# Output-buffer reuse ordering in the node-update pipeline, and peeled first trips in the fallback edge path

A Trainium2 kernel in raw Bass, reviewed for correctness before it was run.

## The reference

~~~python
import numpy as np
import jax
import jax.numpy as jnp
def _softmax(x, axis=-1):
    return jax.nn.softmax(x, axis=axis)
def _gelu(x):
    return jax.nn.gelu(x, approximate=True)
def _silu(x):
    return jax.nn.silu(x)
def _sigmoid(x):
    return jax.nn.sigmoid(x)
def _layernorm(x, axis=-1, eps=1e-05):
    m = jnp.mean(x, axis=axis, keepdims=True)
    v = jnp.var(x, axis=axis, keepdims=True)
    return (x - m) / jnp.sqrt(v + eps)
def _scatter_add(tgt, idx, src, axis=0):
    return tgt.at[idx].add(src)
def _segment_sum(src, seg, n):
    return jax.ops.segment_sum(src, seg, n)
kernel_name = 'mk_gnn_preln_d1_gnn_r8_69c336'
def setup_inputs(seed: int=0):
    np.random.seed(seed)
    _w = jnp.asarray
    def _rec_inputs():
        import jax
        import jax.numpy as jnp
        _gk = jax.random.key(seed)
        x = -0.0003713 + 1 * jax.random.normal(jax.random.fold_in(_gk, 1), (12500, 128), jnp.float32)
        _s = jax.random.randint(jax.random.fold_in(_gk, 2), (100000,), 0, 12500, jnp.int32)
        _d = jax.random.randint(jax.random.fold_in(_gk, 3), (100000,), 0, 12500, jnp.int32)
        _loop = jnp.arange(12500, dtype=jnp.int32)
        src = jnp.concatenate([_s, _d, _loop])
        dst = jnp.concatenate([_d, _s, _loop])
        _o = jnp.argsort(dst, stable=True)
        src = src[_o]
        dst = dst[_o]
        return (x, src, dst)
    x, src, dst = _rec_inputs()
    def _L0_gnn_setup():
        import jax, jax.numpy as jnp
        import numpy as np
        N = 12500
        E = 100000
        IN = 128
        OUT = 128
        def layer_norm(x, g, b, eps=1e-05):
            m = x.mean(-1, keepdims=True)
            v = jnp.mean((x - m) ** 2, axis=-1, keepdims=True)
            return (x - m) * jax.lax.rsqrt(v + eps) * g + b
        key = jax.random.key(seed)
        ks = jax.random.split(key, 8)
        s = 1.0 / np.sqrt(IN)
        x = jax.random.normal(ks[0], (N, IN), jnp.float32)
        edge_index = jax.random.randint(ks[1], (2, E), 0, N)
        batch = jnp.zeros((N,), jnp.int32)
        W1a = jax.random.normal(ks[2], (IN, IN), jnp.float32) * s
        W1b = jax.random.normal(ks[3], (IN, IN), jnp.float32) * s
        ln1_g = jnp.ones((IN,), jnp.float32)
        ln1_b = jnp.zeros((IN,), jnp.float32)
        ln2_g = jnp.ones((IN,), jnp.float32)
        ln2_b = jnp.zeros((IN,), jnp.float32)
        w = jnp.ones((IN,), jnp.float32)
        W2a = jax.random.normal(ks[4], (IN, 2 * IN), jnp.float32) * (1.0 / np.sqrt(2 * IN))
        W2b = jax.random.normal(ks[5], (OUT, IN), jnp.float32) * s
        return {'x': x, 'edge_index': edge_index, 'batch': batch, 'W1a': W1a, 'W1b': W1b, 'ln1_g': ln1_g, 'ln1_b': ln1_b, 'w': w, 'ln2_g': ln2_g, 'ln2_b': ln2_b, 'W2a': W2a, 'W2b': W2b}
    _L0_gnn_all = _L0_gnn_setup()
    _L0_gnn_in = {k: v for k, v in _L0_gnn_all.items() if k in ('W1a', 'W1b', 'ln1_g', 'ln1_b', 'w', 'ln2_g', 'ln2_b', 'W2a', 'W2b')}
    del _L0_gnn_all
    return {'x': x, 'src': src, 'dst': dst, 'L0_gnn_W1a': _L0_gnn_in['W1a'], 'L0_gnn_W1b': _L0_gnn_in['W1b'], 'L0_gnn_ln1_g': _L0_gnn_in['ln1_g'], 'L0_gnn_ln1_b': _L0_gnn_in['ln1_b'], 'L0_gnn_w': _L0_gnn_in['w'], 'L0_gnn_ln2_g': _L0_gnn_in['ln2_g'], 'L0_gnn_ln2_b': _L0_gnn_in['ln2_b'], 'L0_gnn_W2a': _L0_gnn_in['W2a'], 'L0_gnn_W2b': _L0_gnn_in['W2b']}
def reference(x, src, dst, L0_gnn_W1a, L0_gnn_W1b, L0_gnn_ln1_g, L0_gnn_ln1_b, L0_gnn_w, L0_gnn_ln2_g, L0_gnn_ln2_b, L0_gnn_W2a, L0_gnn_W2b):
    import jax
    import jax.numpy as jnp
    def _L0_gnn_ref(x, edge_index, batch, W1a, W1b, ln1_g, ln1_b, w, ln2_g, ln2_b, W2a, W2b):
        import jax, jax.numpy as jnp
        import numpy as np
        N = 12500
        E = 100000
        IN = 128
        OUT = 128
        def layer_norm(x, g, b, eps=1e-05):
            m = x.mean(-1, keepdims=True)
            v = jnp.mean((x - m) ** 2, axis=-1, keepdims=True)
            return (x - m) * jax.lax.rsqrt(v + eps) * g + b
        n = x.shape[0]
        row, col = (edge_index[0], edge_index[1])
        msg = x[row]
        msg = jax.nn.relu(msg @ W1a.T) @ W1b.T
        sums = jax.ops.segment_sum(msg, col, num_segments=n)
        cnt = jax.ops.segment_sum(jnp.ones((msg.shape[0], 1), msg.dtype), col, num_segments=n)
        agg = sums / jnp.maximum(cnt, 1.0)
        agg = layer_norm(agg, ln1_g, ln1_b)
        fx = layer_norm(x + (x - agg) * w, ln2_g, ln2_b)
        out = jnp.concatenate([fx, agg], axis=1)
        return jax.nn.relu(out @ W2a.T) @ W2b.T
    edge_index = jnp.stack([src, dst])
    batch0 = jnp.zeros((12500,), jnp.int32)
    h = jnp.maximum(_layernorm(x, axis=-1), 0.0)
    x = x + _L0_gnn_ref(h, edge_index, batch0, L0_gnn_W1a, L0_gnn_W1b, L0_gnn_ln1_g, L0_gnn_ln1_b, L0_gnn_w, L0_gnn_ln2_g, L0_gnn_ln2_b, L0_gnn_W2a, L0_gnn_W2b)
    return x
_drawn_inputs = setup_inputs
def setup_inputs(seed=0):
    import zlib
    import numpy as np
    out = dict(_drawn_inputs(seed))
    spreads = {'L0_gnn_ln1_g': (1.0, 0.2),
     'L0_gnn_ln1_b': (0.0, 0.1),
     'L0_gnn_w': (1.0, 0.2),
     'L0_gnn_ln2_g': (1.0, 0.2),
     'L0_gnn_ln2_b': (0.0, 0.1)}
    factors = {}
    for name, (base, spread) in spreads.items():
        noise = np.random.default_rng([zlib.crc32(name.encode()), seed]).standard_normal(out[name].shape)
        drawn = base * np.exp(spread * noise) if base else spread * noise
        out[name] = jnp.asarray(drawn.astype(out[name].dtype))
    for name, factor in factors.items():
        out[name] = (out[name] * factor).astype(out[name].dtype)
    return out
~~~

## The kernel before

This version passed the check below.

~~~python
from contextlib import ExitStack
import concourse.bass as bass
from concourse import mybir
F32 = mybir.dt.float32
I32 = mybir.dt.int32
ALU = mybir.AluOpType
ACT = mybir.ActivationFunctionType
AX = mybir.AxisListType
ds = bass.ds
P = 128
EPS = 1e-5
WIN = 64
BATCH = 7
CHUNKS = ((0, 6), (6, 6), (12, 5))
def gnn_kernel(nc, x, src, dst, W1a, W1b, ln1_g, ln1_b, w, ln2_g, ln2_b, W2a, W2b, out):
    N, D = x.shape
    E, = src.shape
    NT = -(-N // P)
    NPAD = NT * P
    LAST = N - (NT - 1) * P
    ET = -(-E // P)
    TPG = sum(n for _, n in CHUNKS)
    NG = -(-ET // TPG)
    NC = len(CHUNKS)
    EB = -(-ET // P)
    NB = NT // BATCH
    FULL = E // P
    TAIL = E - FULL * P
    ACC = NPAD + P
    assert D == P and NT % BATCH == 0 and NB % 2 == 0 and NG == NT and NG % 2 == 0
    assert CHUNKS[-1][0] + CHUNKS[-1][1] == TPG and N + WIN <= ACC
    table = nc.dram_tensor("messages", [NPAD, D], F32, kind="Internal").ap()
    hT_dram = nc.dram_tensor("h_transposed", [P, NPAD], F32, kind="Internal").ap()
    with ExitStack() as ctx:
        def sb(name, shape, dt=F32):
            return ctx.enter_context(nc.sbuf_tensor(name, shape, dt))
        def sem(name):
            return ctx.enter_context(nc.semaphore(name))
        src_raw = sb("src_raw", [P, EB, P], I32)
        dst_raw = sb("dst_raw", [P, EB, P], I32)
        src_f = sb("src_f", [P, EB, P])
        dst_f = sb("dst_f", [P, EB, P])
        idx = sb("idx", [P, (NG + 1) * TPG], I32)
        dst_t = sb("dst_t", [P, NG * TPG])
        key = sb("key", [P, (NG + 1) * TPG])
        base_b = sb("base_b", [P, NG, NC])
        base_i = sb("base_i", [1, NG * NC], I32)
        least = sb("least", [P, NG])
        slack = sb("slack", [P, NG, NC])
        bad = sb("bad", [P, 4])
        flag_i = sb("flag_i", [1, 1], I32)
        ident = sb("ident", [P, P])
        ones = sb("ones", [P, P])
        win = sb("win", [P, WIN])
        eps = sb("eps", [P, 1])
        w_nat = sb("w_nat", [P, 5, P])
        w_T = sb("w_T", [P, 5, P])
        vec = sb("vec", [P, 5])
        vec2 = sb("vec2", [P, 2])
        diag_h = sb("diag_h", [P, P])
        diag_a = sb("diag_a", [P, P])
        xb = sb("xb", [P, 2, BATCH, D])
        hTb = sb("hTb", [P, 2, BATCH * P])
        st1 = sb("st1", [P, 2, BATCH, 6])
        mean2, apart, spread, apart2, var1 = (sb(n, [P, 2, BATCH]) for n in ("mean2", "apart", "spread", "apart2", "var1"))
        sd1 = sb("sd1", [P, 2, BATCH])
        rs1 = sb("rs1", [P, 2, BATCH])
        nm1 = sb("nm1", [P, 2, BATCH])
        acc = sb("acc", [P, ACC])
        cnt = sb("cnt", [1, ACC])
        idx_now = sb("idx_now", [P, 2, TPG], I32)
        gat = sb("gat", [P, 2, TPG, D])
        early = gat[:, :, :, :].rearrange("p q k d -> p (q k) d")
        hb = early[:, 0:2 * BATCH, :].rearrange("p (q k) d -> p q k d", q=2)
        rb = early[:, 2 * BATCH:4 * BATCH, :].rearrange("p (q k) d -> p q k d", q=2)
        hot = sb("hot", [P, 2, TPG, WIN])
        xn = sb("xn", [P, 2, D])
        hn = sb("hn", [P, 2, P])
        sum_now = sb("sum_now", [P, P])
        cnt_now = sb("cnt_now", [1, P])
        st2 = sb("st2", [P, 6])
        mv2 = sb("mv2", [P, 2])
        small = sb("small", [P, 8])
        z1 = sb("z1", [P, D])
        aT = sb("aT", [P, P])
        st3 = sb("st3", [P, 6])
        mv3 = sb("mv3", [P, 2])
        z2 = sb("z2", [P, D])
        fT = sb("fT", [P, P])
        hid = sb("hid", [P, P])
        res = sb("res", [P, 2, D])
        drow = sb("drow", [1, P], I32)
        gT = sb("gT", [P, P])
        ps = ctx.enter_context(nc.psum_tensor("ps", [P, 8, 512], F32))
        flat = ps[:, :, :].rearrange("p b c -> p (b c)")
        psT = [flat[:, 0:BATCH * P], flat[:, 1024:1024 + BATCH * P]]
        psR = [flat[:, 2048:2048 + BATCH * P], flat[:, 3072:3072 + BATCH * P]]
        psS = [ps[:, 0, 0:NC * WIN], ps[:, 1, 0:NC * WIN]]
        psC = [ps[0:1, 2, 0:NC * WIN], ps[0:1, 3, 0:NC * WIN]]
        pRaw, pCnt, pZ1 = ps[:, 4, 0:D], ps[:, 4, 128:129], ps[:, 4, 256:384]
        pY, pZ2 = ps[:, 5, 0:D], ps[:, 5, 256:384]
        pHid, pOut = ps[:, 6, 0:P], ps[:, 7, 0:D]
        src_pad, dst_pad = sem("src_pad"), sem("dst_pad")
        src_in, dst_in = sem("src_in"), sem("dst_in")
        w_in, vec_in = sem("w_in"), sem("vec_in")
        consts = sem("consts")
        src_cast, dst_cast = sem("src_cast"), sem("dst_cast")
        src_turned, dst_turned = sem("src_turned"), sem("dst_turned")
        idx_zero = sem("idx_zero")
        idx_set, dst_set = sem("idx_set"), sem("dst_set")
        base_sent = sem("base_sent")
        prep = sem("prep")
        bad_set, bad_summed, flag_set = sem("bad_set"), sem("bad_summed"), sem("flag_set")
        w_turned, w_set = sem("w_turned"), sem("w_set")
        vec_set, diag_set = sem("vec_set"), sem("diag_set")
        acc_zero = sem("acc_zero")
        x_in = [sem("x_in0"), sem("x_in1")]
        m_stats, m_joined, m_var, m_std, m_rstd, m_norm = (sem(n) for n in ("m_stats", "m_joined", "m_var", "m_std", "m_rstd", "m_norm"))
        m_h, m_hT, m_hTs, m_r, m_relu = (sem(n) for n in ("m_h", "m_hT", "m_hTs", "m_r", "m_relu"))
        r_out = [sem("r_out0"), sem("r_out1")]
        h_out = [sem("h_out0"), sem("h_out1")]
        idx_ready = sem("idx_ready")
        got = [[sem(f"got{q}_{k}") for k in range(TPG)] for q in range(2)]
        gathers_begun = sem("gathers_begun")
        hot_ready = sem("hot_ready")
        tile_used = sem("tile_used")
        group_used = sem("group_used")
        group_summed = sem("group_summed")
        sums_done, cnts_done = sem("sums_done"), sem("cnts_done")
        xn_in, hn_in = [sem("xn_in0"), sem("xn_in1")], [sem("hn_in0"), sem("hn_in1")]
        u_sums = sem("u_sums")
        u_raw, u_small, u_var, u_std, u_scale, u_z1, u_z1T, u_aT, u_y = (
            sem(n) for n in ("u_raw", "u_small", "u_var", "u_std", "u_scale", "u_z1", "u_z1T", "u_aT", "u_y"))
        u_var2, u_std2, u_scale2, u_z2, u_z2T, u_fT, u_hid, u_hids, u_o, u_res = (
            sem(n) for n in ("u_var2", "u_std2", "u_scale2", "u_z2", "u_z2T", "u_fT", "u_hid", "u_hids", "u_o", "u_res"))
        res_out = [sem("res_out0"), sem("res_out1")]
        g_idx, g_row, g_got, g_turned, g_copied, g_sum, g_cnt = (
            sem(n) for n in ("g_idx", "g_row", "g_got", "g_turned", "g_copied", "g_sum", "g_cnt"))
        vectors = (ln1_g, ln1_b, w, ln2_g, ln2_b)
        weights = (W1a, W1b, W2b, W2a[:, 0:D], W2a[:, D:2 * D])
        W1aT, W1bT, W2bT, W2fT, W2gT = (w_T[:, i, :] for i in range(5))
        block = ctx.enter_context(nc.Block())
        @block.sync
        def _(sp):
            for a, raw, pad, came in ((src, src_raw, src_pad, src_in), (dst, dst_raw, dst_pad, dst_in)):
                full = (EB - 1) * P
                sp.dma_start(raw[:, 0:EB - 1, :],
                             a[0:full * P].rearrange("(b p e) -> p b e", p=P, e=P)).then_inc(came, 16)
                sp.wait_ge(pad, 1)
                sp.dma_start(raw[0:FULL - full, EB - 1, :],
                             a[full * P:FULL * P].rearrange("(p e) -> p e", e=P)).then_inc(came, 16)
                sp.dma_start(raw[FULL - full:FULL - full + 1, EB - 1, 0:TAIL],
                             a[FULL * P:E].rearrange("(p e) -> p e", p=1)).then_inc(came, 16)
            def load_x(i, q, wait):
                if wait:
                    sp.wait_ge(m_h, 2 * i + q - 1)
                sp.dma_start(xb[:, q, :, :], x[ds((2 * i + q) * BATCH * P, BATCH * P), :]
                             .rearrange("(t p) d -> p t d", p=P)).then_inc(x_in[q], 16)
            def store_batch(i, q):
                b = 2 * i + q
                sp.wait_ge(m_hTs, b + 1)
                sp.dma_start(hT_dram[:, ds(b * BATCH * P, BATCH * P)], hTb[:, q, :]).then_inc(h_out[q], 16)
                sp.wait_ge(m_relu, b + 1)
                sp.dma_start(table[ds(b * BATCH * P, BATCH * P), :].rearrange("(t p) d -> p t d", p=P),
                             rb[:, q, :, :]).then_inc(r_out[q], 16)
            load_x(0, 0, False)
            load_x(0, 1, False)
            for k, m in enumerate(weights):
                sp.dma_start(w_nat[:, k, :], m).then_inc(w_in, 16)
            for k, v in enumerate(vectors):
                sp.dma_start(vec[:, k:k + 1], v.rearrange("(p o) -> p o", o=1)).then_inc(vec_in, 16)
            with sp.Fori(0, NB // 2 - 2) as i:
                for q in range(2):
                    load_x(i + 1, q, True)
                    store_batch(i, q)
            i = NB // 2 - 2
            load_x(i + 1, 0, True)
            store_batch(i, 0)
            sp.wait_ge(m_h, NB - 2)
            first = (NB - 1) * BATCH * P
            sp.dma_start(xb[:, 1, 0:BATCH - 1, :], x[first:(NT - 1) * P, :]
                         .rearrange("(t p) d -> p t d", p=P)).then_inc(x_in[1], 16)
            sp.dma_start(xb[0:LAST, 1, BATCH - 1, :], x[(NT - 1) * P:N, :]).then_inc(x_in[1], 16)
            store_batch(i, 1)
            store_batch(i + 1, 0)
            store_batch(i + 1, 1)
            for q in range(2):
                sp.wait_ge(h_out[q], 16 * (NB // 2))
            def load_tile(t, q, last=False):
                rows = LAST if last else P
                sp.dma_start(xn[0:rows, q, :], x[ds(t * P, rows), :]).then_inc(xn_in[q], 16)
                sp.dma_start(hn[:, q, :], hT_dram[:, ds(t * P, P)]).then_inc(hn_in[q], 16)
            def store_tile(t, q, last=False):
                rows = LAST if last else P
                sp.wait_ge(u_res, t + 1)
                sp.dma_start(out[ds(t * P, rows), :], res[0:rows, q, :]).then_inc(res_out[q], 16)
            sp.wait_ge(flag_set, 1)
            flag = sp.value_load(flag_i[0:1, 0:1], min_val=0, max_val=1)
            with sp.If(flag != 0):
                sp.dma_start(drow[:, :], dst[0:P].rearrange("(o e) -> o e", o=1)).then_inc(g_row, 16)
                with sp.Fori(1, FULL) as j:
                    sp.wait_ge(g_sum, j)
                    sp.dma_start(drow[:, :], dst[ds(j * P, P)].rearrange("(o e) -> o e", o=1)).then_inc(g_row, 16)
                sp.wait_ge(g_sum, FULL)
                sp.dma_start(drow[:, 0:TAIL], dst[FULL * P:E].rearrange("(o e) -> o e", o=1)).then_inc(g_row, 16)
            load_tile(0, 0)
            load_tile(1, 1)
            with sp.Fori(0, NT // 2 - 2) as i:
                for q in range(2):
                    store_tile(2 * i + q, q)
                    load_tile(2 * i + q + 2, q)
            for t in range(NT - 4, NT):
                store_tile(t, t % 2, last=t == NT - 1)
                if t + 2 < NT:
                    load_tile(t + 2, t % 2, last=t + 2 == NT - 1)
            for q in range(2):
                sp.wait_ge(res_out[q], 16 * (NT // 2))
        @block.gpsimd
        def _(pool):
            nc.gpsimd.memset(src_raw[:, EB - 1, :], 0).then_inc(src_pad, 1)
            nc.gpsimd.memset(dst_raw[:, EB - 1, :], N).then_inc(dst_pad, 1)
            nc.gpsimd.memset(ident[:, :], 0.0).then_inc(consts, 1)
            pool.wait_ge(consts, 1)
            nc.gpsimd.affine_select(out=ident[:, :], in_=ident[:, :], compare_op=ALU.not_equal, fill=1.0, base=0,
                                    pattern=[[-1, P]], channel_multiplier=1).then_inc(consts, 1)
            nc.gpsimd.memset(ones[:, :], 1.0).then_inc(consts, 1)
            nc.gpsimd.memset(eps[:, :], EPS).then_inc(consts, 1)
            nc.gpsimd.iota(win[:, :], pattern=[[1, WIN]], base=0, channel_multiplier=0,
                           allow_small_or_imprecise_dtypes=True).then_inc(consts, 1)
            nc.gpsimd.iota(least[:, :], pattern=[[P, NG]], base=-P, channel_multiplier=0,
                           allow_small_or_imprecise_dtypes=True).then_inc(consts, 1)
            nc.gpsimd.memset(idx[:, EB * P:], 0).then_inc(consts, 1)
            nc.gpsimd.memset(dst_t[:, EB * P:], float(N)).then_inc(consts, 1)
            nc.gpsimd.memset(key[:, NG * TPG:], 0.0).then_inc(consts, 1)
            nc.gpsimd.memset(acc[:, :], 0.0).then_inc(acc_zero, 1)
            nc.gpsimd.memset(cnt[:, :], 0.0).then_inc(acc_zero, 1)
            pool.wait_ge(flag_set, 1)
            for q in range(2):
                pool.wait_ge(r_out[q], 16 * (NB // 2))
            flag = pool.value_load(flag_i[0:1, 0:1], min_val=0, max_val=1)
            def gather(q, k, index):
                return nc.gpsimd.indirect_dma_start(
                    out=gat[:, q, k, :], out_offset=None, in_=table,
                    in_offset=bass.IndirectOffsetOnAxis(ap=index, axis=0))
            def gather_group(i, q, first):
                pool.wait_ge(idx_ready, 2 * i + q + 1)
                if not first:
                    pool.wait_ge(group_used, 2 * i + q - 1)
                pool.sem_inc(gathers_begun, 1)
                for k in range(TPG):
                    gather(q, k, idx_now[:, q, k:k + 1]).then_inc(got[q][k], 16)
            with pool.If(flag == 0):
                for q in range(2):
                    gather_group(0, q, True)
                with pool.Fori(1, NG // 2) as i:
                    for q in range(2):
                        gather_group(i, q, False)
            with pool.Else():
                with pool.Fori(0, ET) as j:
                    pool.wait_ge(g_idx, j + 1)
                    pool.wait_ge(g_turned, j)
                    pool.sem_inc(gathers_begun, 1)
                    gather(0, 0, idx_now[:, 0, 0:1]).then_inc(g_got, 16)
        @block.tensor
        def _(pe):
            pe.wait_ge(consts, 9)
            for n, (f, cast, turned, free) in enumerate(((src_f, src_cast, src_turned, None),
                                                         (dst_f, dst_cast, dst_turned, idx_set))):
                pe.wait_ge(cast, 1)
                if free is not None:
                    pe.wait_ge(free, 1)
                for b in range(EB):
                    last = nc.tensor.transpose(flat[:, b * P:(b + 1) * P], f[:, b, :], ident[:, :])
                last.then_inc(turned, 1)
            pe.wait_ge(w_in, 16 * len(weights))
            for k in range(len(weights)):
                last = nc.tensor.transpose(flat[:, 2048 + k * P:2048 + (k + 1) * P], w_nat[:, k, :], ident[:, :])
            last.then_inc(w_turned, 1)
            pe.wait_ge(dst_set, 1)
            for c, (first, _) in enumerate(CHUNKS):
                last = nc.tensor.matmul(ps[:, 6, c * NG:(c + 1) * NG], ones[0:1, :],
                                        dst_t[0:1, first:NG * TPG:TPG], start=True, stop=True)
            last.then_inc(base_sent, 1)
            pe.wait_ge(bad_set, 1)
            nc.tensor.matmul(ps[0:1, 7, 0:1], ones[:, 0:1], bad[:, 3:4], start=True, stop=True).then_inc(bad_summed, 1)
            pe.wait_ge(w_set, 1)
            pe.wait_ge(flag_set, 1)
            def turn_h(i, q):
                b = 2 * i + q
                pe.wait_ge(m_h, b + 1)
                if not (isinstance(i, int) and b < 2):
                    pe.wait_ge(m_hTs, b - 1)
                for k in range(BATCH):
                    last = nc.tensor.transpose(psT[q][:, k * P:(k + 1) * P], hb[:, q, k, :], ident[:, :])
                last.then_inc(m_hT, 1)
            def multiply_h(i, q):
                b = 2 * i + q
                pe.wait_ge(m_hTs, b + 1)
                if not (isinstance(i, int) and b < 2):
                    pe.wait_ge(m_relu, b - 1)
                for k in range(BATCH):
                    last = nc.tensor.matmul(psR[q][:, k * P:(k + 1) * P], hTb[:, q, k * P:(k + 1) * P], W1aT,
                                            start=True, stop=True)
                last.then_inc(m_r, 1)
            for q in range(2):
                turn_h(0, q)
                multiply_h(0, q)
            with pe.Fori(1, NB // 2) as i:
                for q in range(2):
                    turn_h(i, q)
                    multiply_h(i, q)
            pe.wait_ge(m_relu, NB)
            pe.wait_ge(diag_set, 2)
            pe.wait_ge(acc_zero, 2)
            def raw(t, q):
                pe.wait_ge(u_sums, 2 * t + 2)
                nc.tensor.matmul(pRaw, sum_now[:, :], W1bT, start=True, stop=True)
                nc.tensor.matmul(pCnt, cnt_now[:, :], ones[0:1, 0:1], start=True, stop=True).then_inc(u_raw, 1)
            def turn_agg(t, q):
                pe.wait_ge(u_z1, t + 1)
                nc.tensor.transpose(pZ1, z1[:, :], ident[:, :]).then_inc(u_z1T, 1)
            def mix(t, q, i):
                pe.wait_ge(u_aT, t + 1)
                pe.wait_ge(hn_in[q], 16 * (i + 1))
                nc.tensor.matmul(pY, hn[:, q, :], diag_h[:, :], start=True, stop=False)
                nc.tensor.matmul(pY, aT[:, :], diag_a[:, :], start=False, stop=True).then_inc(u_y, 1)
            def turn_fx(t, q):
                pe.wait_ge(u_z2, t + 1)
                nc.tensor.transpose(pZ2, z2[:, :], ident[:, :]).then_inc(u_z2T, 1)
            def hidden(t, q):
                pe.wait_ge(u_fT, t + 1)
                nc.tensor.matmul(pHid, W2fT, fT[:, :], start=True, stop=False)
                nc.tensor.matmul(pHid, W2gT, aT[:, :], start=False, stop=True).then_inc(u_hid, 1)
            def project(t, q):
                pe.wait_ge(u_hids, t + 1)
                nc.tensor.matmul(pOut, hid[:, :], W2bT, start=True, stop=True).then_inc(u_o, 1)
            def step(k, i, q):
                t = 2 * i + q
                if k == 0:
                    raw(t, q)
                if k == 2:
                    turn_agg(t, q)
                if k == 5:
                    mix(t, q, i)
                if k == 8:
                    turn_fx(t, q)
                if k == 11:
                    hidden(t, q)
                if k == 14:
                    project(t, q)
            def group(i, q, first):
                g = 2 * i + q
                pe.wait_ge(hot_ready, g + 1)
                if not first:
                    pe.wait_ge(sums_done, NC * (g - 1))
                    pe.wait_ge(cnts_done, NC * (g - 1))
                for c, (k0, n) in enumerate(CHUNKS):
                    for k in range(k0, k0 + n):
                        pe.wait_ge(got[q][k], 16 * (i + 1))
                        nc.tensor.matmul(psS[q][:, c * WIN:(c + 1) * WIN], gat[:, q, k, :], hot[:, q, k, :],
                                         start=k == k0, stop=k == k0 + n - 1)
                        last = nc.tensor.matmul(psC[q][:, c * WIN:(c + 1) * WIN], ones[:, 0:1], hot[:, q, k, :],
                                                start=k == k0, stop=k == k0 + n - 1)
                        if k == TPG - 1:
                            last.then_inc(group_used, 1)
                        if not first:
                            step(k, i - 1, q)
            flag = pe.value_load(flag_i[0:1, 0:1], min_val=0, max_val=1)
            with pe.If(flag == 0):
                for q in range(2):
                    group(0, q, True)
                with pe.Fori(1, NG // 2) as i:
                    for q in range(2):
                        group(i, q, False)
                for q in range(2):
                    for k in range(TPG):
                        step(k, NT // 2 - 1, q)
            with pe.Else():
                with pe.Fori(0, ET) as j:
                    pe.wait_ge(g_got, 16 * (j + 1))
                    pe.wait_ge(g_copied, j)
                    nc.tensor.transpose(ps[:, 0, 0:P], gat[:, 0, 0, :], ident[:, :]).then_inc(g_turned, 1)
                with pe.Fori(0, NT // 2) as i:
                    for q in range(2):
                        for k in range(TPG):
                            step(k, i, q)
        @block.scalar
        def _(act):
            act.wait_ge(consts, 9)
            def std(i, q):
                b = 2 * i + q
                act.wait_ge(m_var, b + 1)
                nc.scalar.activation(sd1[:, q, :], var1[:, q, :], ACT.Sqrt, bias=eps[:, 0:1]).then_inc(m_std, 1)
            def normalise(i, q):
                b = 2 * i + q
                act.wait_ge(m_norm, b + 1)
                if not (isinstance(i, int) and b < 2):
                    act.wait_ge(m_hT, b - 1)
                for k in range(BATCH):
                    last = nc.scalar.activation(hb[:, q, k, :], xb[:, q, k, :], ACT.Relu,
                                                scale=rs1[:, q, k:k + 1], bias=nm1[:, q, k:k + 1])
                last.then_inc(m_h, 1)
            def relu(i, q):
                b = 2 * i + q
                act.wait_ge(m_r, b + 1)
                if not (isinstance(i, int) and b < 2):
                    act.wait_ge(r_out[q], 16 * i)
                nc.scalar.activation(rb[:, q, :, :].rearrange("p t d -> p (t d)"), psR[q], ACT.Relu).then_inc(m_relu, 1)
            std(0, 0)
            normalise(0, 0)
            std(0, 1)
            normalise(0, 1)
            relu(0, 0)
            std(1, 0)
            normalise(1, 0)
            relu(0, 1)
            with act.Fori(1, NB // 2 - 1) as i:
                std(i, 1)
                normalise(i, 1)
                relu(i, 0)
                std(i + 1, 0)
                normalise(i + 1, 0)
                relu(i, 1)
            i = NB // 2 - 1
            std(i, 1)
            normalise(i, 1)
            relu(i, 0)
            relu(i, 1)
            act.wait_ge(vec_in, 16 * len(vectors))
            with act.Fori(0, NT) as t:
                act.wait_ge(u_small, 3 * t + 3)
                nc.scalar.activation(small[:, 3:4], small[:, 2:3], ACT.Sqrt).then_inc(u_std, 1)
                act.wait_ge(u_z1T, t + 1)
                nc.scalar.activation(aT[:, :], pZ1, ACT.Identity, scale=vec[:, 0:1], bias=vec[:, 1:2]).then_inc(u_aT, 1)
                act.wait_ge(u_var2, t + 1)
                nc.scalar.activation(small[:, 5:6], mv3[:, 1:2], ACT.Sqrt, bias=eps[:, 0:1]).then_inc(u_std2, 1)
                act.wait_ge(u_z2T, t + 1)
                nc.scalar.activation(fT[:, :], pZ2, ACT.Identity, scale=vec[:, 3:4], bias=vec[:, 4:5]).then_inc(u_fT, 1)
                act.wait_ge(u_hid, t + 1)
                nc.scalar.activation(hid[:, :], pHid, ACT.Relu).then_inc(u_hids, 1)
        @block.vector
        def _(dve):
            dve.wait_ge(consts, 9)
            dve.wait_ge(src_in, 48)
            nc.vector.tensor_copy(src_f[:, :, :], src_raw[:, :, :]).then_inc(src_cast, 1)
            dve.wait_ge(dst_in, 48)
            nc.vector.tensor_copy(dst_f[:, :, :], dst_raw[:, :, :]).then_inc(dst_cast, 1)
            dve.wait_ge(src_turned, 1)
            nc.vector.tensor_copy(idx[:, 0:EB * P], flat[:, 0:EB * P]).then_inc(idx_set, 1)
            dve.wait_ge(dst_turned, 1)
            nc.vector.tensor_copy(dst_t[:, 0:EB * P], flat[:, 0:EB * P]).then_inc(dst_set, 1)
            dve.wait_ge(w_turned, 1)
            nc.vector.tensor_copy(w_T[:, :, :].rearrange("p k d -> p (k d)"),
                                  flat[:, 2048:2048 + 5 * P]).then_inc(w_set, 1)
            dve.wait_ge(vec_in, 16 * len(vectors))
            nc.vector.tensor_scalar(vec2[:, 0:1], vec[:, 2:3], 1.0, None, ALU.add).then_inc(vec_set, 1)
            nc.vector.tensor_scalar(vec2[:, 1:2], vec[:, 2:3], -1.0, None, ALU.mult).then_inc(vec_set, 1)
            dve.wait_ge(vec_set, 2)
            nc.vector.tensor_scalar(diag_h[:, :], ident[:, :], vec2[:, 0:1], None, ALU.mult).then_inc(diag_set, 1)
            nc.vector.tensor_scalar(diag_a[:, :], ident[:, :], vec2[:, 1:2], None, ALU.mult).then_inc(diag_set, 1)
            dve.wait_ge(base_sent, 1)
            nc.vector.tensor_copy(base_b[:, :, :].rearrange("p g c -> p c g"),
                                  ps[:, 6, 0:NC * NG].rearrange("p (c g) -> p c g", c=NC)).then_inc(prep, 1)
            dve.wait_ge(prep, 1)
            dve.wait_ge(dst_set, 1)
            nc.vector.tensor_copy(base_i[:, :], base_b[0:1, :, :].rearrange("p g c -> p (g c)")).then_inc(prep, 1)
            by_group = lambda a: a[:, 0:NG * TPG].rearrange("p (g k) -> p g k", k=TPG)
            for c, (k0, n) in enumerate(CHUNKS):
                nc.vector.tensor_tensor(by_group(key)[:, :, k0:k0 + n], by_group(dst_t)[:, :, k0:k0 + n],
                                        base_b[:, :, c:c + 1].broadcast_to([P, NG, n]), ALU.subtract).then_inc(prep, 1)
            nc.vector.tensor_tensor(slack[:, :, :], base_b[:, :, :],
                                    least[:, :].unsqueeze(2).broadcast_to([P, NG, NC]), ALU.subtract).then_inc(prep, 1)
            dve.wait_ge(prep, 6)
            nc.vector.tensor_reduce(bad[:, 0:1], key[:, 0:NG * TPG], AX.X, ALU.max).then_inc(prep, 1)
            nc.vector.tensor_reduce(bad[:, 1:2], key[:, 0:NG * TPG], AX.X, ALU.min).then_inc(prep, 1)
            nc.vector.tensor_reduce(bad[:, 2:3], slack[:, :, :], AX.XY, ALU.min).then_inc(prep, 1)
            dve.wait_ge(prep, 9)
            nc.vector.tensor_scalar(bad[:, 3:4], bad[:, 0:1], float(WIN), None, ALU.is_ge).then_inc(prep, 1)
            for m in (1, 2):
                dve.wait_ge(prep, 9 + m)
                last = nc.vector.scalar_tensor_tensor(out=bad[:, 3:4], in0=bad[:, m:m + 1], scalar=0.0,
                                                      in1=bad[:, 3:4], op0=ALU.is_lt, op1=ALU.add)
                last.then_inc(prep if m == 1 else bad_set, 1)
            dve.wait_ge(bad_summed, 1)
            nc.vector.tensor_scalar(flag_i[:, :], ps[0:1, 7, 0:1], 1.0, None, ALU.min).then_inc(flag_set, 1)
            def stats(i, q, extra=0):
                b = 2 * i + q
                dve.wait_ge(x_in[q], 16 * (i + 1) + extra)
                for k in range(BATCH):
                    last = nc.vector.bn_stats(st1[:, q, k, :], xb[:, q, k, :])
                last.then_inc(m_stats, 1)
                dve.wait_ge(m_stats, b + 1)
                ev, od = st1[:, q, :, 0:3], st1[:, q, :, 3:6]
                nc.vector.tensor_tensor(mean2[:, q, :], ev[:, :, 1], od[:, :, 1], ALU.add)
                nc.vector.tensor_tensor(apart[:, q, :], ev[:, :, 1], od[:, :, 1], ALU.subtract)
                nc.vector.tensor_tensor(spread[:, q, :], ev[:, :, 2], od[:, :, 2], ALU.add).then_inc(m_joined, 1)
                dve.wait_ge(m_joined, 2 * b + 1)
                nc.vector.scalar_tensor_tensor(out=apart2[:, q, :], in0=apart[:, q, :], scalar=0.25, in1=apart[:, q, :],
                                               op0=ALU.mult, op1=ALU.mult).then_inc(m_joined, 1)
                dve.wait_ge(m_joined, 2 * b + 2)
                nc.vector.scalar_tensor_tensor(out=var1[:, q, :], in0=spread[:, q, :], scalar=1.0 / D, in1=apart2[:, q, :],
                                               op0=ALU.mult, op1=ALU.add).then_inc(m_var, 1)
                dve.wait_ge(m_std, b + 1)
                if not (isinstance(i, int) and b < 2):
                    dve.wait_ge(m_h, b - 1)
                nc.vector.reciprocal(rs1[:, q, :], sd1[:, q, :]).then_inc(m_rstd, 1)
                dve.wait_ge(m_rstd, b + 1)
                nc.vector.scalar_tensor_tensor(out=nm1[:, q, :], in0=mean2[:, q, :], scalar=-0.5, in1=rs1[:, q, :],
                                               op0=ALU.mult, op1=ALU.mult).then_inc(m_norm, 1)
            def keep_h(i, q):
                b = 2 * i + q
                dve.wait_ge(m_hT, b + 1)
                if not (isinstance(i, int) and b < 2):
                    dve.wait_ge(h_out[q], 16 * i)
                    dve.wait_ge(m_r, b - 1)
                nc.vector.tensor_copy(hTb[:, q, :], psT[q]).then_inc(m_hTs, 1)
            stats(0, 0)
            stats(0, 1)
            keep_h(0, 0)
            stats(1, 0)
            keep_h(0, 1)
            with dve.Fori(1, NB // 2 - 1) as i:
                stats(i, 1)
                keep_h(i, 0)
                stats(i + 1, 0)
                keep_h(i, 1)
            i = NB // 2 - 1
            stats(i, 1, extra=16)
            keep_h(i, 0)
            keep_h(i, 1)
            def ready_group(i, q, first):
                g = 2 * i + q
                if not first:
                    dve.wait_ge(group_used, g - 1)
                nc.vector.tensor_copy(idx_now[:, q, :], idx[:, ds(g * TPG, TPG)]).then_inc(idx_ready, 1)
                nc.vector.tensor_tensor(hot[:, q, :, :], win[:, :].unsqueeze(1).broadcast_to([P, TPG, WIN]),
                                        key[:, ds(g * TPG, TPG)].unsqueeze(2).broadcast_to([P, TPG, WIN]),
                                        ALU.is_equal).then_inc(hot_ready, 1)
            def add_group(i, q):
                g = 2 * i + q
                dve.wait_ge(group_used, g + 1)
                for c in range(NC):
                    at = dve.value_load(base_i[0:1, ds(g * NC + c, 1)], min_val=0, max_val=N)
                    dve.wait_ge(sums_done, g * NC + c)
                    nc.vector.tensor_tensor(acc[:, ds(at, WIN)], acc[:, ds(at, WIN)],
                                            psS[q][:, c * WIN:(c + 1) * WIN], ALU.add).then_inc(sums_done, 1)
                    dve.wait_ge(cnts_done, g * NC + c)
                    nc.vector.tensor_tensor(cnt[:, ds(at, WIN)], cnt[:, ds(at, WIN)],
                                            psC[q][:, c * WIN:(c + 1) * WIN], ALU.add).then_inc(cnts_done, 1)
            def update(i, q):
                t = 2 * i + q
                nc.vector.tensor_copy(sum_now[:, :], acc[:, ds(t * P, P)]).then_inc(u_sums, 1)
                nc.vector.tensor_copy(cnt_now[:, :], cnt[:, ds(t * P, P)]).then_inc(u_sums, 1)
                dve.wait_ge(u_raw, t + 1)
                nc.vector.bn_stats(st2[:, :], pRaw)
                nc.vector.tensor_scalar(small[:, 0:1], pCnt, 1.0, None, ALU.max).then_inc(u_small, 1)
                dve.wait_ge(u_small, 3 * t + 1)
                nc.vector.scalar_tensor_tensor(out=small[:, 1:2], in0=small[:, 0:1], scalar=EPS, in1=small[:, 0:1],
                                               op0=ALU.mult, op1=ALU.mult).then_inc(u_small, 1)
                dve.drain()
                nc.vector.bn_aggr(mv2[:, :], st2[:, :]).then_inc(u_var, 1)
                dve.wait_ge(u_small, 3 * t + 2)
                dve.wait_ge(u_var, t + 1)
                nc.vector.tensor_tensor(small[:, 2:3], small[:, 1:2], mv2[:, 1:2], ALU.add).then_inc(u_small, 1)
                dve.wait_ge(u_std, t + 1)
                nc.vector.reciprocal(small[:, 4:5], small[:, 3:4]).then_inc(u_scale, 1)
                dve.wait_ge(u_scale, t + 1)
                nc.vector.tensor_scalar(z1[:, :], pRaw, mv2[:, 0:1], small[:, 4:5],
                                        ALU.subtract, ALU.mult).then_inc(u_z1, 1)
                dve.wait_ge(u_y, t + 1)
                nc.vector.bn_stats(st3[:, :], pY)
                dve.drain()
                nc.vector.bn_aggr(mv3[:, :], st3[:, :]).then_inc(u_var2, 1)
                dve.wait_ge(u_std2, t + 1)
                nc.vector.reciprocal(small[:, 6:7], small[:, 5:6]).then_inc(u_scale2, 1)
                dve.wait_ge(u_scale2, t + 1)
                dve.wait_ge(u_var2, t + 1)
                nc.vector.tensor_scalar(z2[:, :], pY, mv3[:, 0:1], small[:, 6:7],
                                        ALU.subtract, ALU.mult).then_inc(u_z2, 1)
                dve.wait_ge(u_o, t + 1)
                dve.wait_ge(xn_in[q], 16 * (i + 1))
                if not (isinstance(i, int) and i < 1):
                    dve.wait_ge(res_out[q], 16 * i)
                nc.vector.tensor_tensor(res[:, q, :], pOut, xn[:, q, :], ALU.add).then_inc(u_res, 1)
            dve.wait_ge(acc_zero, 2)
            flag = dve.value_load(flag_i[0:1, 0:1], min_val=0, max_val=1)
            with dve.If(flag == 0):
                ready_group(0, 0, True)
                ready_group(0, 1, True)
                add_group(0, 0)
                ready_group(1, 0, False)
                add_group(0, 1)
                with dve.Fori(1, NG // 2) as i:
                    for q in range(2):
                        ready_group(i + q, 1 - q, False)
                        dve.wait_ge(sums_done, NC * (2 * i + q))
                        dve.wait_ge(cnts_done, NC * (2 * i + q))
                        update(i - 1, q)
                        add_group(i, q)
                dve.wait_ge(sums_done, NC * NG)
                dve.wait_ge(cnts_done, NC * NG)
                for q in range(2):
                    update(NT // 2 - 1, q)
            with dve.Else():
                def add_edges(j, n):
                    dve.wait_ge(g_row, 16 * (j + 1))
                    dve.wait_ge(g_turned, j + 1)
                    nc.vector.tensor_copy(gT[:, :], ps[:, 0, 0:P]).then_inc(g_copied, 1)
                    dve.drain()
                    with dve.Fori(0, n) as e:
                        at = dve.value_load(drow[0:1, ds(e, 1)], min_val=0, max_val=N - 1)
                        nc.vector.tensor_tensor(acc[:, ds(at, 1)], acc[:, ds(at, 1)], gT[:, ds(e, 1)], ALU.add)
                        nc.vector.tensor_tensor(cnt[:, ds(at, 1)], cnt[:, ds(at, 1)], ones[0:1, 0:1], ALU.add)
                        dve.drain()
                    dve.drain().then_inc(g_sum, 1)
                with dve.Fori(0, FULL) as j:
                    nc.vector.tensor_copy(idx_now[:, 0, 0:1], idx[:, ds(j, 1)]).then_inc(g_idx, 1)
                    add_edges(j, P)
                nc.vector.tensor_copy(idx_now[:, 0, 0:1], idx[:, FULL:FULL + 1]).then_inc(g_idx, 1)
                add_edges(FULL, TAIL)
                dve.wait_ge(g_sum, ET)
                with dve.Fori(0, NT // 2) as i:
                    for q in range(2):
                        update(i, q)
_INS = ['x', 'src', 'dst', 'L0_gnn_W1a', 'L0_gnn_W1b', 'L0_gnn_ln1_g', 'L0_gnn_ln1_b', 'L0_gnn_w', 'L0_gnn_ln2_g',
        'L0_gnn_ln2_b', 'L0_gnn_W2a', 'L0_gnn_W2b']
def kernel(**inputs):
    import numpy as _np
    import concourse.bacc as _bacc
    from concourse import mybir as _mybir
    from concourse.bass_utils import run_bass_kernel_spmd as _run
    nc = _bacc.Bacc("TRN2", target_bir_lowering=False, num_devices=1)
    arrays, args = {}, []
    for name in _INS:
        a = _np.ascontiguousarray(inputs[name])
        arrays[f"in_{name}_dram"] = a
        args.append(nc.dram_tensor(f"in_{name}_dram", a.shape, _mybir.dt.from_np(a.dtype), kind="ExternalInput").ap())
    out = nc.dram_tensor("out_0_dram", inputs['x'].shape, _mybir.dt.float32, kind="ExternalOutput").ap()
    gnn_kernel(nc, *args, out)
    r = _run(nc, [arrays], core_ids=[0])
    return r.results[0]["out_0_dram"]
~~~

## The change

The change moves the wait that protects the two halves of `res` from the Vector engine to the Sync engine. Sync now waits for a tile's store to land before it loads the next input tile of the same parity, so the Vector engine's existing wait on `xn_in[q]` also covers reuse of `res`. In the fallback path, the first gather and the first transpose are peeled out of their loops, so that no wait is issued for a count of zero.

~~~diff
--- before.py
+++ after.py
@@ -207,12 +207,14 @@
             load_tile(1, 1)
             with sp.Fori(0, NT // 2 - 2) as i:
                 for q in range(2):
                     store_tile(2 * i + q, q)
+                    sp.wait_ge(res_out[q], 16 * (i + 1))
                     load_tile(2 * i + q + 2, q)
             for t in range(NT - 4, NT):
                 store_tile(t, t % 2, last=t == NT - 1)
                 if t + 2 < NT:
+                    sp.wait_ge(res_out[t % 2], 16 * (t // 2 + 1))
                     load_tile(t + 2, t % 2, last=t + 2 == NT - 1)
             for q in range(2):
                 sp.wait_ge(res_out[q], 16 * (NT // 2))
         @block.gpsimd
@@ -255,13 +257,17 @@
                 with pool.Fori(1, NG // 2) as i:
                     for q in range(2):
                         gather_group(i, q, False)
             with pool.Else():
-                with pool.Fori(0, ET) as j:
+                def gather_tile(j, first):
                     pool.wait_ge(g_idx, j + 1)
-                    pool.wait_ge(g_turned, j)
+                    if not first:
+                        pool.wait_ge(g_turned, j)
                     pool.sem_inc(gathers_begun, 1)
                     gather(0, 0, idx_now[:, 0, 0:1]).then_inc(g_got, 16)
+                gather_tile(0, True)
+                with pool.Fori(1, ET) as j:
+                    gather_tile(j, False)
         @block.tensor
         def _(pe):
             pe.wait_ge(consts, 9)
             for n, (f, cast, turned, free) in enumerate(((src_f, src_cast, src_turned, None),
@@ -375,12 +381,16 @@
                 for q in range(2):
                     for k in range(TPG):
                         step(k, NT // 2 - 1, q)
             with pe.Else():
-                with pe.Fori(0, ET) as j:
+                def turn_tile(j, first):
                     pe.wait_ge(g_got, 16 * (j + 1))
-                    pe.wait_ge(g_copied, j)
+                    if not first:
+                        pe.wait_ge(g_copied, j)
                     nc.tensor.transpose(ps[:, 0, 0:P], gat[:, 0, 0, :], ident[:, :]).then_inc(g_turned, 1)
+                turn_tile(0, True)
+                with pe.Fori(1, ET) as j:
+                    turn_tile(j, False)
                 with pe.Fori(0, NT // 2) as i:
                     for q in range(2):
                         for k in range(TPG):
                             step(k, i, q)
@@ -578,10 +588,8 @@
                 nc.vector.tensor_scalar(z2[:, :], pY, mv3[:, 0:1], small[:, 6:7],
                                         ALU.subtract, ALU.mult).then_inc(u_z2, 1)
                 dve.wait_ge(u_o, t + 1)
                 dve.wait_ge(xn_in[q], 16 * (i + 1))
-                if not (isinstance(i, int) and i < 1):
-                    dve.wait_ge(res_out[q], 16 * i)
                 nc.vector.tensor_tensor(res[:, q, :], pOut, xn[:, q, :], ALU.add).then_inc(u_res, 1)
             dve.wait_ge(acc_zero, 2)
             flag = dve.value_load(flag_i[0:1, 0:1], min_val=0, max_val=1)
             with dve.If(flag == 0):
~~~

## The check

The check is the build for the chip, then a run in the instruction-level simulator with its race detector on. The run must end, and the outputs must be finite and agree with the reference within bounds. The ways it can end:

A. it passes
B. a data race: two accesses to the same memory (SBUF, PSUM or DRAM) that nothing orders, a PSUM bank conflict among them
C. a semaphore race: a wait that different increments can meet, or an increment or clear that is not ordered with a wait and can change what the wait sees
D. deadlock or hang: instructions wait on each other for ever, whether the build finds the cycle, the simulator stops, or the run times out
E. NaN or inf turns up in an output or on the way
F. wrong values: finite, but they differ from the reference by more than the check allows
G. a read of memory that was never written or still holds another tile's data, or an access out of bounds
H. the build refuses the kernel: no space, an operand or instruction that the hardware rules do not allow, or a check of the builder such as low-precision accumulation
I. the chip stops the program with an error

## The review, before the run

**`res` reuse (highest risk).** The Vector engine writes `res[:, q, :]` in `update`, and the store in `store_tile` reads it. The direct guard `dve.wait_ge(res_out[q], 16 * i)` is gone, so another chain must order store i before the write of trip i+1 at the same q.
- Sync stores tile 2i+q, which brings `res_out[q]` to 16(i+1).
- It then executes `sp.wait_ge(res_out[q], 16 * (i + 1))` and only afterwards issues `load_tile(2 * i + q + 2, q)`.
- That load brings `xn_in[q]` to 16(i+2).
- The write of trip i+1 follows `dve.wait_ge(xn_in[q], 16 * (i + 1))` evaluated at i+1, which is 16(i+2).

The load that satisfies the Vector wait was issued after the old store had fully landed. The full count is awaited, which the Trainium skill (DMA: Bandwidth & Descriptors) requires before data counts as landed.

This chain passes through a DMA's issuing engine. The version that passed already relies on that: gathers overwrite the `hb` part of `gat` after Pool's `r_out` wait, and PE's reads of `hb` reach Pool only through Sync's `m_relu` wait and the store.

**Counts at the edges.** N=12500 gives NT=98.
- The Sync loop runs i=0..46, stores tiles 0..93 and loads up to tile 95.
- In the tail, t=94 waits `res_out[0]` for 16·48, and tiles 0,2,…,94 are 48 stores.
- t=95 gives the same count on `res_out[1]`.
- t=96 and t=97 load nothing. The closing waits need 16·49, and each parity has 49 stores.
- Tiles 0 and 1 load without a wait, and their `res` halves have no earlier reader.

Every trip has exactly the cover that the old wait gave.

**Semaphore races.** One store per parity is in flight, because Sync waits for it before the next store of that parity. Only that store's increments can meet the wait. `xn_in[q]` is also unambiguous: load t+2 follows `u_res` of tile t, which follows the Vector wait for tile t. `hn_in[q]` is ordered the same way, through `u_y` and then `u_res`.

**Deadlock.** The new Sync wait depends only on a store Sync has already issued, and that store waits for nothing. Tile t+1 was loaded earlier, so its update proceeds while Sync waits. The load of t+2 already followed `u_res` of tile t, so no cycle is added, only latency.

**`xn` and `hn` reuse.** `store_tile` still waits `u_res` at t+1 before the overwrite. That covers the Vector read of `xn` and PE's read of `hn`.

**Fallback path.** The old first-trip waits were for `g_turned` ≥ 0 and `g_copied` ≥ 0, which always hold. The peeled trip keeps `g_idx` ≥ 1 on Pool and `g_got` ≥ 16 on PE. The loops then run j=1..ET−1, with ET=1661.
- Gather j overwrites `gat[:, 0, 0, :]` only after transpose j−1.
- Transpose j overwrites bank 0 only after copy j−1.
- `idx_now` is rewritten only after `g_turned` shows that the previous gather finished.
- The first transpose into bank 0 follows PE's earlier waits on `m_hTs` and `m_relu`, so the phase-one reader is done.

Increment totals are unchanged at 1661 each. With these inputs a 768-edge chunk spans about 45 nodes against WIN=64, so this branch probably does not run.

**Build.** The peeled calls pass Python integers to the same waits and DMAs. Straight-line code before a loop inside a branch already occurs in the `If` arms. Sync evaluates one more loop expression. No shape, buffer or bank changes.

**Numerics and uninitialised reads.** No arithmetic changes. The last tile still stores 84 rows, and the stale rows of `xn` below them are old finite data.

**Least trusted place:** the indirect `res` ordering through `xn_in`. The counts close it on every trip.

Chances: A 94%, B 2%, C 1.5%, D 1%, E 0.2%, F 0.4%, G 0.2%, H 0.6%, I 0.1%.

Forecast: A

## The result

The version passed the check.

## Which parts matter

Each of these was run through the same check:

- the change without its part at lines 211 to 211 (from `load_tile(2 * i + q + 2, q)`) of the kernel before: passed the check
- the change without its part at lines 259 to 264 (from `with pool.Fori(0, ET) as j:`) of the kernel before: passed the check
- the change without its part at lines 379 to 383 (from `with pe.Fori(0, ET) as j:`) of the kernel before: passed the check

## Why

**Reuse of `res`.** The Vector engine writes `res[:, q, :]` and Sync's store reads it two tiles before the next write of the same half. The direct Vector wait on `res_out[q]` is gone.

What orders the two now runs through Sync. `store_tile(2 * i + q, q)` issues the store, and `sp.wait_ge(res_out[q], 16 * (i + 1))` holds Sync until it has fully counted. Only then does `load_tile(2 * i + q + 2, q)` issue. The Vector engine cannot write that half again before `dve.wait_ge(xn_in[q], 16 * (i + 1))`, taken at its own next trip, sees that load.

The numbers fit. NT is 98, so each parity has 49 stores. The loop stores tiles 0 to 93. At t=94 and t=95 the tail waits for 16·48 on each parity, exactly what has been issued by then. The closing waits ask for 16·49.

**The loop wait was not what this check needed.** The run without it passed, with the Vector wait also gone. In that run only program order on Sync stands between a store and the load behind it for tiles 0 to 93; the two tail waits were still in place.

A likely reason is that the hazard is a write after a read, so the store only has to have read `res`. The Trainium skill (DMA: Bandwidth & Descriptors) says that, within one queue of one DMA engine, a later descriptor's completion means an earlier one has finished reading. The loop's stores and loads all have 128 rows, which by that page's rule spread over 16 engines on both sides, and `xn_in[q]` waits for the full 16.

Whether the race detector applies that rule, or accepts the order for another reason, is not shown.

**Slips that would break it (not run).** With a count of `16 * (i + 2)`, Sync would wait in its first trip for 32 on `res_out[0]`, which stands at 16. The only instruction that adds more is a later store in Sync's own code, so it would hang. Putting the wait ahead of `store_tile` would hang the same way, for 16 against 0.

**Fallback peels.** The dropped waits asked for zero on the first trip and could not block. The peeled calls keep `g_idx` at 1 and `g_got` at 16, and `Fori(1, ET)` with the peeled call gives 1661 trips on each engine, as before. Each of the two runs that kept one old loop passed too, so the zero-count waits did no harm in this check.

A slip here would be `Fori(1, ET)` without `gather_tile(0, True)` (not run). Pool would wait first for `g_idx` at 2. In the Vector engine's code, the wait for `g_turned` at 1 inside `add_edges` comes before the second increment of `g_idx`. PE would wait for a gather that Pool never issues. In a run, that hang comes about only if the branch is taken.

**Not settled.** Nothing shown says that the fallback ran. About 45 nodes per 768-edge chunk against `WIN = 64` suggests `flag` was 0, so those lines may only have been built. Apart from the kernel before, which has none of the change, no run leaves out the tail wait, both Sync waits together, or the removal of the Vector wait.

## On a chip

As written, the reuse of `res` rests on a full completion count, which the Trainium skill (DMA: Bandwidth & Descriptors) gives as the point where data has landed, so real DMA timing should not upset it. The variant without the loop wait would rest on DMA queue order for tiles 0 to 93, and nothing shown tests that on a chip. By the code, the fallback arm is also open, since the inputs probably do not take it; the cost of the added Sync wait was not measured.

## The review in hindsight

The forecast was right. The deciding step was tracing "The load that satisfies the Vector wait was issued after the old store had fully landed" and then counting stores per parity through the tail: 48 at t=94 and t=95, 49 at the end. It also noted that the new wait concerns a store already issued, which, with the counts right, rules out a hang at that wait.

One real flaw is in a supporting example: the review says that PE's reads of `hb` "reach Pool only through Sync's `m_relu` wait and the store". The Vector engine waits for `m_hT` in `keep_h` for every batch before its first increment of `idx_ready`, and Pool waits for `idx_ready` in `gather_group`, so there is a second path, and the example does not show that the earlier version relied on the DMA chain. The conclusion for `res` does not depend on it. Showing that the old store had landed was a sound step for `res`; the hazard needs only that the store has finished reading, and the run without the loop wait shows that this check does not need the loop wait. Queue order between the store and the load behind it, both issued by Sync with 128 rows, was visible in `store_tile` and `load_tile`.

Saying that the fallback branch "probably does not run" was the right caution: the pass gives little evidence about the peeled trips.

## What to carry to other kernels

When a buffer's guard moves from the writing engine to the engine that issues its DMAs, trace the new chain from the store's completion to the next write, and count the stores issued before every wait, tail trips included. Ask whether the hazard needs the store to have landed or only to have read its source: the run without the loop wait passed, but that is no ground for dropping the wait on a chip. A run that passes with a wait left out shows that this check does not need it, not why. When edited code sits in a branch, work out from the inputs whether the branch runs before taking a pass as evidence for it.
